# A change to a kernel

A Trainium2 kernel in raw Bass. Each change is traced through the code before it is run; then its result is given, and at the end why.

## The inputs

From the reference program:

~~~python
kernel_name = 'mk_gps_d2_gnn_r8_4cd7da'
~~~

The reference program's inputs, by name, type and shape:

~~~text
x: float32 [1024, 512]
src: int32 [33792]
dst: int32 [33792]
edge_attr_64: float32 [33792, 64]
L0_gnn_Wq: float32 [512, 512]
L0_gnn_bq: float32 [512]
L0_gnn_Wk: float32 [512, 512]
L0_gnn_bk: float32 [512]
L0_gnn_Wv: float32 [512, 512]
L0_gnn_bv: float32 [512]
L0_mix_w_qkv: float32 [512, 1536]
L0_mix_w_out: float32 [512, 512]
L0_mix_b_out: float32 [512]
L0_ffn_switch_w: float32 [16, 512]
L0_ffn_switch_b: float32 [16]
L0_ffn_expert_w: float32 [16, 512, 512]
L0_ffn_expert_b: float32 [16, 512]
L1_gnn_u: float32 [1, 16]
L1_gnn_W1: float32 [576, 1024]
L1_gnn_b1: float32 [1024]
L1_gnn_W2: float32 [1024, 512]
L1_gnn_b2: float32 [512]
L1_mix_base_centers: float32 [8, 16, 64]
L1_mix_center_deltas: float32 [8, 16, 64]
L1_mix_log_scales: float32 [8, 16]
L1_mix_log_amps: float32 [8, 16]
L1_mix_movement_scale_param: float32 [1]
L1_mix_temperature: float32 [1]
L1_mix_qkv_w: float32 [1536, 512]
L1_mix_out_w: float32 [512, 512]
L1_ffn_router_w: float32 [64, 512]
L1_ffn_w1: float32 [256, 512]
L1_ffn_b1: float32 [256]
L1_ffn_w2: float32 [512, 256]
L1_ffn_b2: float32 [512]
~~~

## The kernel

This version passes the check below. Parts that the changes do not touch are left out, as marked.

~~~python
from contextlib import ExitStack
import numpy as np
import concourse.bass as bass
from concourse import mybir
F32 = mybir.dt.float32
F32R = mybir.dt.float32r
I32 = mybir.dt.int32
BF16 = mybir.dt.bfloat16
U32 = mybir.dt.uint32
U16 = mybir.dt.uint16
I16 = mybir.dt.int16
ALU = mybir.AluOpType
ACT = mybir.ActivationFunctionType
AX = mybir.AxisListType.X
P = 128
N = 1024
D = 512
T = N // P
C = D // P
HALF = N // 2
TH = T // 2
# ... lines 22 to 24 left out
NCH = EDGES // CHUNK
# ... lines 26 to 35 left out
LOADS = 4
EDGE_RING = LOADS * 4
# ... lines 38 to 43 left out
E2 = 64
CAP2 = 512
HID = 1024
FFN = 256
HEADS = 8
PAIRS = HEADS // 2
HD = D // HEADS
# ... lines 51 to 56 left out
BIG = 3.0e38
ATT_SCALE = float(1.0 / np.sqrt(np.float32(D)))
MIX_SCALE = 1.0 / float(np.sqrt(HD)) / N
K_ID, K_TRI, K_IOTA, K_ONE = 0, 128, 256, 384
K_TOK, K_REV16, K_REV64, K_LOQ, K_LOK, K_CUP, K_CDN = 512, 520, 536, 600, 601, 602, 668
# ... lines 62 to 116 left out
    for step in routed_attention_steps():
# ... lines 118 to 137 left out
        for th in range(2):
# ... lines 139 to 146 left out
    for step in splat_steps():
# ... lines 148 to 157 left out
    for step in attention_steps():
        if step[0] in ("mT", "oU", "oT"):
# ... lines 160 to 167 left out
        elif step in LAST_BANKS:
            add(*step, bank=LAST_BANKS[step])
    return jobs
def routed_attention_steps():
    between = {(5, 1): [("xT", 1, 0), ("xT", 1, 1)], (6, 0): [("xT", 1, 2), ("xT", 1, 3)],
               (7, 0): [("lT", 0, 0)], (8, 0): [("rt0", 0)]}
    steps = []
# ... lines 175 to 183 left out
F_ORDER = [(0, 0), (1, 0), (0, 1), (1, 1)]
ROUTED = 2
# ... lines 186 to 190 left out
def splat_steps():
    steps = []
    for c in range(PAIRS + 1):
        logits = [("L", c - 1, it, jh) for it in range(T) for jh in range(2)] if c else []
# ... lines 195 to 201 left out
        for i, (job, count) in enumerate(zip(work, behind)):
            steps.append(job)
            steps += logits[:count]
            logits = logits[count:]
# ... lines 206 to 210 left out
    for step in splat_steps():
# ... lines 212 to 214 left out
        if step[0] in ("p", "V1", "mT"):
# ... lines 216 to 227 left out
def attention_steps():
    steps = []
    lag = 3
    for n in range(UNITS + lag):
        if n < UNITS:
            steps.append(("E", n))
        if n >= lag and (n - lag) % T == 0 and n >= lag + 2 * T and (n - lag) // T - 2 != 2 * PAIRS - 3:
            steps.append(("oT", (n - lag) // T - 2))
        if n >= lag:
            steps.append(("O", n - lag))
        if n == 1:
            steps.append(("mT", PAIRS - 1))
        group, place = divmod(n - lag, T)
        if group > 0 and place == 2:
            steps.append(("oU", group - 1))
        if group > 0 and place == 3:
            steps.append(("oN", group - 1))
        if group == 2 * PAIRS - 1 and place == 4:
            steps.append(("oT", group - 1))
# ... lines 247 to 262 stand in the diff
           ("W2b", 1, ("HW", 0, 1, 3)), ("Lq", 0, ("H", 1, 1, 3)), ("Lk", 1, ("HW", 1, 1, 3)),
           ("Lv", 0, ("p", "q", 3, 1)), ("Lo", 1, ("p", "k", 3, 1)), ("F", 0, ("O", 7, 1))]
ROW_LOADS = [(0, 2), (2, 8), (8, 16)]
GROUPS = [((0, 2), (2, 4), (4, 6), (6, 8)), ((0, 4), (4, 7), (7, 8)), ((0, 2), (2, 4), (4, 8)), ((0, 4), (4, 7), (7, 8))]
def build(nc, a):
    jobs = plan_jobs()
    index = {name: i for i, (name, _) in enumerate(jobs)}
    assert len(index) == len(jobs)
    bank_of = dict(jobs)
# ... lines 272 to 275 left out
    windex = {name: i for i, (name, _, _) in enumerate(WEIGHTS)}
    stage_of, place_of, loads = {}, {}, [0] * 4
    for name, _, _ in WEIGHTS:
        stage_of[name] = {"W1a": 2, "W2a": 3, "F": 0}.get(name, (loads[0] + loads[1]) % 2)
# ... lines 280 to 283 left out
    with ExitStack() as ctx:
        def sb(name, shape, dt=F32):
            return ctx.enter_context(nc.sbuf_tensor(name, shape, dt))
        def f32(ap):
            return ap[:].bitcast(F32)
        def sem(name):
            return ctx.enter_context(nc.semaphore(name))
        xn = sb("xn", [P, T, D])
        arena_at = -(-nc.sbuf_base // 32) * 32
        arena = sb("arena", [P, 4 * T * D + 6 * P])
        wraw_at = -(-nc.sbuf_base // 32) * 32
        wraw = sb("wraw", [P, 2, C * D])
        slot = [sb(f"slot{i}", [P, 2, C, D], F32R) for i in range(4)]
        xT = [sb(f"xT{i}", [P, 2, C, HALF], F32R) for i in range(2)]
# ... lines 298 to 302 left out
        rowa, rowb = rows[:, 0:D], rows[:, D:2 * D]
# ... lines 304 to 307 left out
        bank = ctx.enter_context(nc.psum_tensor("bank", [P, 8, 512], F32))
        iota = kst[:, K_IOTA:K_IOTA + P]
        ident = kst[:, K_ID:K_ID + P]
        tri = kst[:, K_TRI:K_TRI + P]
        ones = kst[:, K_ONE:K_ONE + P]
        edges = arena[:, 0:EDGE_RING * EK * EA].rearrange("p (c k d) -> p c k d", k=EK, d=EA)
        AW = T * D
        xres = arena[:, 0:AW].rearrange("p (t d) -> p t d", t=T)
# ... lines 316 to 323 left out
        VW = T * HEADS * (HD + 1)
# ... lines 325 to 332 left out
        big6 = arena[:, AW:AW + 8 * D].rearrange("p (r t e) -> p r t e", r=8, t=T)
        csquare = gath[:, 0, :]
        flat = xn[:, :, :].rearrange("p t d -> p (t d)")
# ... lines 336 to 356 left out
        staging = [wraw[:, 0, :], wraw[:, 1, :]] + [xn[:, TH * i:TH * (i + 1), :].rearrange("p t d -> p (t d)") for i in range(2)]
# ... lines 358 to 373 left out
        mv = cols[:, 48:64].rearrange("p (t s) -> p t s", t=T)
        rstd = cols[:, 64:72]
        c_a, c_b, c_c, c_d, c_e, c_f, c_g, c_h = (cols[:, 72 + 8 * i:80 + 8 * i] for i in range(8))
# ... lines 377 to 380 left out
        bias_hl = nc.alloc_sbuf_tensor_at("bias_hl", [P, 2, 2 * C], F32R, offset=arena_at + 4 * (AW + D))
        bias_product, bias_sum = cols[:, 88:92], cols[:, 92:93]
        f1c = cols[:, 168:170]
        means = cols[:, 160:168]
        negc = cols[:, 173:174]
        sbrow = sb("sbrow", [P, EXPERTS])
# ... lines 387 to 394 stand in the diff
        rwT = dstf[:, :, :].rearrange("p c k -> p (c k)")[:, 0:C * E2].rearrange("p (c e) -> p c e", c=C)
        par = dstf[:, :, :].rearrange("p c k -> p (c k)")[:, 192:192 + 10 * PAIRS].rearrange("p (r c) -> p r c", c=PAIRS)
        mx = key[:, 8 * T:12 * T].bitcast(F32).rearrange("p (c b t) -> p c b t", c=2, b=2)
        def dram(name, shape, dt=F32):
            return nc.dram_tensor(name, shape, dt, kind="Internal").ap()
# ... lines 400 to 402 left out
        mdram = dram("row_maxima", (PAIRS, 2, 2, N))
        mm_done = sem("mm_done")
        evicted = [sem(f"evicted{b}") for b in range(8)]
        hi_done = sem("hi_done")
        w_in = [sem(f"w_in{i}") for i in range(4)]
        w_hi = sem("w_hi")
        w_split = sem("w_split")
# ... lines 410 to 437 left out
        std_ready = sem("std_ready")
        xn_ready = sem("xn_ready")
        masked = sem("masked")
        exp_done = sem("exp_done")
        chain = sem("vector_chain")
        achain = sem("scalar_chain")
        logit_ready = sem("logit_ready")
        router_hi = sem("router_hi")
        router_split = sem("router_split")
        lexp_done = sem("lexp_done")
        onehot_ready = sem("onehot_ready")
# ... lines 449 to 462 left out
        rowb_in = sem("rowb_in")
# ... lines 464 to 478 left out
        p_lo = sem("p_lo")
        p_used = sem("p_used")
        m_stored = sem("m_stored")
        m_in = sem("m_in")
        o_ready = sem("o_ready")
# ... lines 484 to 489 stand in the diff
        out_sent = sem("out_sent")
        def side_number(step):
            _, side, c, th = step
            return 4 * c + 2 * "qk".index(side) + th
        def side_step(kind, i):
            return (kind, "qk"[i // 2 % 2], i // 4, i % 2)
        def finished(eng, *name):
            eng.wait_ge(mm_done, index[name] + 1)
        def emptied(eng, *name):
            eng.wait_ge(evicted[bank_of[name]], turn_of[name] + 1)
        def group_number(layer, g):
            return sum(len(x) for x in GROUPS[:layer]) + g
        def at(*name):
            return bank[:, bank_of[name], :]
# ... lines 504 to 554 left out
        def mirror(eng, v, copy):
            for part_ in range(2):
# ... lines 557 to 561 left out
                ins.then_inc(evicted[bank_of[("GT", part_, v)]], 1)
# ... lines 563 to 578 left out
        def _(sp):
            xv = a["x"].rearrange("(t p) d -> p t d", p=P)
            for i in range(4):
                sp.dma_start(xn[:, 2 * i:2 * i + 2, :], xv[:, 2 * i:2 * i + 2, :]).then_inc(x_in[i], 16)
# ... lines 583 to 620 left out
            def load_edges(j):
                lo = EDGE_RING // LOADS * j
                hi = min(lo + EDGE_RING // LOADS, NCH)
# ... lines 624 to 650 left out
            sp.dma_start(xres, a["x"].rearrange("(t p) d -> p t d", p=P)).then_inc(xres_in, 16)
            finished(sp, "segT", 1)
            sp.dma_start(rowa, a["L0_gnn_bv"].rearrange("(a d) -> a d", a=1).to_broadcast([P, D])).then_inc(rows_in, 16)
            sp.dma_start(rowb, a["L0_mix_b_out"].rearrange("(a d) -> a d", a=1).to_broadcast([P, D])).then_inc(rows_in, 16)
# ... lines 655 to 658 left out
            def load_rows(group):
                lo, hi = ROW_LOADS[group]
                rows = f32(slot[2 + lo // 8])[0:CAPR, :, :, :].rearrange("p v c d -> p (v c) d")[:, lo % 8:lo % 8 + hi - lo, :]
                sp.dma_start(rows, xbuf[lo * CAPR:hi * CAPR].rearrange("(e p) d -> p e d", p=CAPR)).then_inc(xb_in[group], 16)
# ... lines 663 to 670 left out
            sp.dma_start(par[:, 8, 0:1], a["L1_mix_movement_scale_param"].rearrange("(a b) -> a b", a=1).to_broadcast([P, 1])).then_inc(par_in, 16)
            sp.dma_start(par[:, 8, 1:2], a["L1_mix_temperature"].rearrange("(a b) -> a b", a=1).to_broadcast([P, 1])).then_inc(par_in, 16)
            sp.wait_ge(bias_added, 1)
            sp.dma_start(rowa, a["L1_gnn_b2"].rearrange("(a d) -> a d", a=1).to_broadcast([P, D])).then_inc(rowa_in, 16)
            sp.dma_start(rowb, a["L1_ffn_b2"].rearrange("(a d) -> a d", a=1).to_broadcast([P, D])).then_inc(rowb_in, 16)
# ... lines 676 to 702 left out
            sp.wait_ge(w_split, windex["Lo"] + 1)
            sp.dma_start(rwT, a["rwT"].rearrange("(c p) e -> p c e", p=P)).then_inc(rw_in, 16)
            ov = a["out"].rearrange("(t p) d -> t p d", p=P)
            for t in range(T):
                sp.wait_ge(y_ready, t + 1)
                sp.dma_start(ov[t], xres[:, t, :]).then_inc(out_sent, 16)
            sp.wait_ge(out_sent, 16 * T)
        @blk.gpsimd
        def _(pool):
# ... lines 712 to 716 left out
            pool.dma_start(base.rearrange("p v c -> p c v"), spand.rearrange("(a c) v -> a c v", a=1).to_broadcast([P, NCH, SPANS])).then_inc(base_in, 16)
            pool.wait_ge(buf_cleared, 16)
            for t in range(T):
                pool.wait_ge(route_ready, 1 + t // TH)
                pool.wait_ge(xn_ready, T + t + 1)
                pool.indirect_dma_start(xbuf, bass.IndirectOffsetOnAxis(ap=idx[:, 0, t:t + 1], axis=0),
                                        xn[:, t, :], None).then_inc(rows_sent, 16)
            for e in range(EXPERTS):
                if e >= 4:
                    emptied(pool, "eY", e - 4)
                pool.dma_start(eb[e % 4], a["L0_ffn_expert_b"][e:e + 1].to_broadcast([CAPR, D])).then_inc(eb_in[e % 4], 16)
# ... lines 728 to 735 left out
            pool.wait_ge(xn_ready, 3 * T)
            for t in range(T):
                pool.tensor_tensor(xres[:, t, :], xres[:, t, :], xn[:, t, :], ALU.add).then_inc(rows_added, 1)
                pool.wait_ge(rows_added, 2 * t + 1)
                pool.tensor_tensor(xres[:, t, :], xres[:, t, :], rowa, ALU.add).then_inc(rows_added, 1)
            for i in range(4 * PAIRS):
                pool.wait_ge(sq_hi, i + 1)
                pool.tensor_tensor(split_sq[:, i % 4, 1], raw_sq[:, i % 4], f32(split_sq[:, i % 4, 0]), ALU.subtract).then_inc(sq_lo, 1)
            pool.wait_ge(w_split, windex["Lv"] + 1)
            pool.wait_ge(sq_lo, 4 * PAIRS)
            pool.memset(f32(lone_keys)[64:128], 0.0).then_inc(keys_zeroed, 1)
            pool.wait_ge(keys_zeroed, 1)
            for c in range(PAIRS):
                finished(pool, "L", c, T - 1, 1)
                if c >= 2:
                    finished(pool, "E", 2 * T * (c - 1) - 1)
                both = slot[3][0:64, c // 2, 2 * (c % 2):2 * (c % 2) + 2, :].rearrange("p a i -> p (a i)")
# ... lines 753 to 759 stand in the diff
        @blk.tensor
        def _(pe):
            def open_bank(*name):
                if turn_of[name]:
                    pe.wait_ge(evicted[bank_of[name]], turn_of[name])
                return at(*name)
            def close(ins):
                ins.then_inc(mm_done, 1)
            def mm3(out, L, R, start, stop, **kw):
                pe.matmul(out, L[1], R[0], start=start, stop=False, **kw)
                pe.matmul(out, L[0], R[0], start=False, stop=False, **kw)
                return pe.matmul(out, L[0], R[1], start=False, stop=stop, **kw)
            def turn_rows(layer, t):
                pe.wait_ge(xn_ready, layer * T + t + 1)
# ... lines 774 to 781 left out
            def product(name, L, R, ks=C, waits=None):
# ... lines 783 to 790 left out
            def last_router_logits():
                for th in range(2):
                    for t in range(th * TH, (th + 1) * TH):
                        turn_rows(3, t)
                    pe.wait_ge(router_split, 2)
# ... lines 796 to 828 left out
            pe.wait_ge(w_split, windex["mWk"] + 1)
# ... lines 830 to 834 left out
            pe.wait_ge(w_split, windex["mWv"] + 1)
# ... lines 836 to 842 left out
            pe.wait_ge(w_split, windex["mWo"] + 1)
# ... lines 844 to 846 left out
            pe.wait_ge(w_split, windex["mWqT"] + 1)
# ... lines 848 to 853 left out
            pe.wait_ge(w_split, windex["WqT"] + 1)
# ... lines 855 to 857 left out
            def key_weight(k):
                if k == 0:
                    pe.wait_ge(half_split, 1)
                elif k == TWO:
                    pe.wait_ge(w_split, windex["WkT"] + 1)
# ... lines 863 to 1020 left out
            for hh in range(2):
                for th in range(2):
                    pe.wait_ge(w_split, windex[("W1a", "W1b")[hh]] + 1)
# ... lines 1024 to 1036 left out
                    pe.wait_ge(w_split, windex[("W2a", "W2b")[hh]] + 1)
# ... lines 1038 to 1050 left out
            def logits(step):
# ... lines 1052 to 1069 left out
            for step in splat_steps():
                if step[0] == "p":
                    _, side, c, th = step
                    n = "qk".index(side)
                    if c == 0:
                        pe.wait_ge(w_split, windex[("Lq", "Lk")[n]] + 1)
                    product(step, lambda k: sl(n, k, c * P, c * P + P), lambda k: hl(xT[th], k))
                elif step[0] == "d2":
# ... lines 1078 to 1080 left out
                    o = open_bank(*step)
                    pe.matmul(o, onesblk[:, :], split_sq[:, i % 4, 0, 1], start=True, stop=False)
                    pe.matmul(o, onesblk[:, :], split_sq[:, i % 4, 1, 1], start=False, stop=False)
                    close(mm3(o, [at_[:, c, :] for at_ in centers], [split_sq[:, i % 4, v, 0] for v in range(2)], False, True))
                elif step[0] == "L":
                    logits(step)
                elif step[0] == "mT":
                    turn_maxima(step)
                elif step[0] == "V1":
                    if step[1] == 0:
# ... lines 1091 to 1097 stand in the diff
                if step == ("E", 1):
                    emptied(pe, "V1", 5)
                if step == ("O", 0):
                    for t in range(T):
                        emptied(pe, "V1", t)
                    pe.wait_ge(vone_set, 1)
                if step[0] == "mT":
                    turn_maxima(step)
                elif step[0] == "oU":
                    g = step[1]
                    for b in range(2):
                        emptied(pe, "O", g, b)
# ... lines 1110 to 1146 left out
                elif step[0] == "X3":
                    t = step[1]
                    if t == 0:
                        pe.wait_ge(w_split, windex["Lo"] + 1)
# ... lines 1151 to 1158 left out
                elif step[0] == "lT":
                    th = step[2]
                    pe.wait_ge(router_split, 2)
                    for t in range(th * TH, (th + 1) * TH):
                        emptied(pe, "xT", 3, t)
                    o = open_bank(*step)
                    for k in range(C):
                        ins = mm3(o[0:E2, :], hl(rwP, k), hl(xT[th], k), k == 0, k == C - 1)
                    close(ins)
                elif step[0] == "rt1":
                    o = open_bank("rt1")
                    for t in range(T):
                        if t % TH == 0:
                            emptied(pe, "lT", 1, t // TH)
                        ins = pe.transpose(o[:, t * E2:(t + 1) * E2], lT[1][:, chunk(t)], ident[0:E2, 0:E2])
                    close(ins)
                elif step[0] == "F1":
# ... lines 1176 to 1192 stand in the diff
        def used(eng, n):
            if last_of_group(n):
                finished(eng, "O", n // T, 1)
            else:
                eng.wait_ge(p_used, n // T * (T - 1) + n % T + 1)
# ... lines 1198 to 1203 left out
        def _(act):
            steps = [0]
            def link(ins):
                steps[0] += 1
                ins.then_inc(achain, 1)
                act.wait_ge(achain, steps[0])
            def split_weight(name):
                i = windex[name]
                _, s, after = WEIGHTS[i]
                act.wait_ge(w_in[stage_of[name]], 16 * (place_of[name] + (2 if name == "F" else 1)))
                if after:
                    finished(act, *after)
                act.activation(slot[s][:, 0, :, :].rearrange("p c d -> p (c d)"), staging[stage_of[name]], ACT.Copy).then_inc(w_hi, 1)
            def hi(name, **kw):
                (h, _), src = target(name)
                finished(act, *name)
                act.activation(h, src, kw.pop("func", ACT.Copy), **kw).then_inc(hi_done, 1)
            def deviation(layer, g):
                w = slice(*GROUPS[layer][g])
                act.wait_ge(var_ready, group_number(layer, g) + 1)
                act.activation(rstd[:, w], rstd[:, w], ACT.Sqrt).then_inc(std_ready, 1)
# ... lines 1225 to 1251 left out
            act.wait_ge(w_in[stage_of["WkT"]], 16 * (place_of["WkT"] + 1))
            raw = staging[stage_of["WkT"]].rearrange("p (c d) -> p c d", c=C)
            act.activation(slot[2][:, 0, 0:TWO, :], raw[:, 0:TWO], ACT.Copy).then_inc(half_hi, 1)
            act.activation(slot[2][:, 0, TWO:C, :], raw[:, TWO:C], ACT.Copy).then_inc(w_hi, 1)
            def copy_edges(r, ring):
                act.activation(ecopy[:, r, :, 0:EA], edges[:, ring], ACT.Copy).then_inc(edges_copied, 1)
            emptied(act, "R")
            def middle(i, name):
# ... lines 1260 to 1269 left out
                elif name[0] == "S":
                    _, it, jh = name
                    if (it, jh) == (0, 0):
                        split_weight("Wv")
                        act.wait_ge(small_in, 80)
                        act.activation(swP[:, 0], swT[:, :, :], ACT.Copy).then_inc(router_hi, 1)
                    finished(act, *name)
                    act.activation(scores[:, it, jh * HALF:(jh + 1) * HALF], at(*name), ACT.Identity,
                                   bias=rcol[:, it:it + 1], scale=ATT_SCALE).then_inc(evicted[bank_of[name]], 1)
# ... lines 1279 to 1300 left out
            def exponentials(t):
                act.wait_ge(masked, t + 1)
                act.activation(scores[:, t, :], scores[:, t, :], ACT.Exp, bias=c_a[:, t:t + 1],
                               accum_out=c_b[:, t:t + 1]).then_inc(exp_done, 1)
# ... lines 1305 to 1328 left out
            act.wait_ge(logit_ready, 1)
            act.activation(tail[:, 1], tail[:, 1], ACT.Exp).then_inc(lexp_done, 1)
            act.wait_ge(par_in, 64)
            act.activation(par[:, 2:4, :], par[:, 0:2, :], ACT.Exp).then_inc(par_exp, 1)
            act.activation(par[:, 9, 0:1], par[:, 8, 0:1], ACT.Exp, scale=-1.0).then_inc(par_exp, 1)
            def expert_high(e, half):
# ... lines 1335 to 1339 left out
                act.activation(slot[e % 2][:, 0, part_, :], ering[:, e % WRING, part_, :], ACT.Copy).then_inc(ew_hi, 1)
# ... lines 1341 to 1345 left out
            for e in range(EXPERTS):
# ... lines 1347 to 1349 left out
                act.activation(xbT[e % 2][:, 0], at("eT", e)[:, 0:C * CAPR].rearrange("p (c s) -> p c s", c=C), ACT.Copy).then_inc(xb_hi, 1)
# ... lines 1351 to 1377 left out
            for step in splat_steps():
                if step[0] == "p":
# ... lines 1380 to 1387 left out
                    act.activation(raw_sq[:, i % 4, 1], at(*step), ACT.Square).then_inc(evicted[bank_of[step]], 1)
                    emptied(act, *step)
                    act.activation(split_sq[:, i % 4, 0], raw_sq[:, i % 4], ACT.Copy).then_inc(sq_hi, 1)
                    if step == ("p", "q", PAIRS - 1, 1):
                        split_weight("Lv")
                elif step[0] == "d2":
# ... lines 1394 to 1400 left out
                    w = pring[:, i % 4, 0:HALF]
                    act.activation(w, at(*step), ACT.Exp,
                                   bias=par[:, 5, c:c + 1], scale=par[:, 4, c:c + 1]).then_inc(evicted[bank_of[step]], 1)
                    emptied(act, *step)
                    if side == "q":
                        link(act.activation(w, w, ACT.Identity, scale=par[:, 6, c:c + 1]))
                    act.activation(pring[:, i % 4, HALF:2 * HALF].bitcast(F32R), w, ACT.Copy).then_inc(wh_ready, 1)
                elif step[0] == "V1":
                    hi(step)
            def p_high(n):
                emptied(act, "E", n)
                if n >= 3:
                    used(act, n - 3)
# ... lines 1414 to 1419 stand in the diff
                    n = step[1]
                    finished(act, *step)
                    if n >= 3:
                        act.wait_ge(p_lo, n - 2)
                    b = bank_of[step]
                    act.activation(pexp[:, n % 3], bank[:, b:b + 2, :], ACT.Exp).then_inc(evicted[b], 1)
# ... lines 1426 to 1429 left out
                if step[0] == "O" and last_of_group(step[1]):
# ... lines 1431 to 1433 left out
                    for b in range(2):
                        finished(act, "O", g, b)
                        act.activation(otmp[:, b, :], bank[0:HD + 1, 6 + b, :], ACT.Copy).then_inc(evicted[6 + b], 1)
                if step[0] == "oT":
                    hi(step)
                if step == ("E", 3 * UNITS // 4):
                    split_weight("Lo")
                if step == ("oT", 2 * PAIRS - 1):
                    split_weight("F")
# ... lines 1443 to 1461 stand in the diff
                    act.activation(xn[:, 2 * f + th, :], at(*step), ACT.Gelu, bias=f1c[:, f:f + 1]).then_inc(evicted[bank_of[step]], 1)
                    emptied(act, *step)
                    act.activation(slot[2][:, 0, 2 * f + th, :], xn[:, 2 * f + th, :], ACT.Copy).then_inc(f_hi, 1)
        @blk.vector
        def _(dve):
            steps = [0]
            def link(ins):
                steps[0] += 1
                ins.then_inc(chain, 1)
                dve.wait_ge(chain, steps[0])
            def split_weight(name):
                i = windex[name]
                s = WEIGHTS[i][1]
                dve.wait_ge(w_hi, i + 1)
                flat = slot[s][:, :, :, :].rearrange("p v c d -> p v (c d)")
                dve.tensor_tensor(flat[:, 1], staging[stage_of[name]], f32(flat[:, 0]), ALU.subtract).then_inc(w_split, 1)
            def lo(name, bias=None, op=ALU.add):
# ... lines 1479 to 1484 left out
                ins.then_inc(evicted[bank_of[name]], 1)
# ... lines 1486 to 1488 left out
            def variance(layer, g):
                w = slice(*GROUPS[layer][g])
                dve.tensor_scalar(rstd[:, w], mv[:, w, 1], EPS, None, ALU.add).then_inc(var_ready, 1)
            def normalise(layer, g, src):
                w = slice(*GROUPS[layer][g])
                dve.wait_ge(std_ready, group_number(layer, g) + 1)
                link(dve.reciprocal(rstd[:, w], rstd[:, w]))
                for t in range(*GROUPS[layer][g]):
                    dve.tensor_scalar(xn[:, t, :], src(t), mv[:, t, 0:1], rstd[:, t:t + 1], ALU.subtract, ALU.mult).then_inc(xn_ready, 1)
# ... lines 1498 to 1515 left out
            dve.tensor_reduce(ends[:, 2:3], far, AX, ALU.max).then_inc(ends_ready, 1)
            dve.scalar_tensor_tensor(key[:, :], dsti, float(N), srci, ALU.mult, ALU.add).then_inc(keys_ready, 1)
# ... lines 1518 to 1561 left out
            ins.then_inc(evicted[bank_of[("VK",)]], 1)
# ... lines 1563 to 1715 left out
            for t in range(T):
                finished(dve, "XB", t)
                dve.tensor_tensor(xres[:, t, :], at("XB", t), xres[:, t, :], ALU.add).then_inc(evicted[bank_of[("XB", t)]], 1)
            for t in range(T - 4, T):
                emptied(dve, "XB", t)
            L, X, OH, Y, Z = (tail[:, i] for i in range(5))
            def over_e(ap, e):
                return ap.unsqueeze(2).to_broadcast([P, ap.shape[1], e])
            def over_t(lo_, e, tiles=T):
                return kst[:, lo_:lo_ + e].unsqueeze(1).to_broadcast([P, tiles, e])
            def by_tile(name):
                return at(*name)[:, 0:TH * EXPERTS].rearrange("p (t e) -> p t e", t=TH)
            def choose(th):
# ... lines 1729 to 1731 left out
                dve.tensor_tensor(L[:, w], by_tile(name), sbrow[:, :].unsqueeze(1).to_broadcast([P, TH, EXPERTS]),
                                  ALU.add).then_inc(evicted[bank_of[name]], 1)
# ... lines 1734 to 1736 left out
                if th:
                    ins.then_inc(logit_ready, 1)
# ... lines 1739 to 1741 left out
                dve.tensor_tensor(OH[:, w], Y[:, w], over_e(c_b[:, w], EXPERTS), ALU.is_equal).then_inc(onehot_ready, 1)
            def place(th):
                w = slice(th * TH, (th + 1) * TH)
                tot, cum = ("tot0", th), ("cum0", th)
                finished(dve, *cum)
                finished(dve, *tot)
                dve.wait_ge(onehot_ready, th + 1)
# ... lines 1749 to 1755 left out
                ins.then_inc(evicted[bank_of[tot]], 1)
                emptied(dve, *tot)
                dve.tensor_tensor(Z[:, w], by_tile(cum), Z[:, w], ALU.add).then_inc(evicted[bank_of[cum]], 1)
# ... lines 1759 to 1768 left out
                dve.tensor_tensor(idx[:, 0, w], c_d[:, w], c_e[:, w], ALU.add).then_inc(route_ready, 1)
            for step in routed_attention_steps():
# ... lines 1771 to 1777 left out
                elif step[0] == "AV":
# ... lines 1779 to 1782 left out
                    dve.scalar_tensor_tensor(xres[:, s, :], at("AV", s), c_d[:, s:s + 1], xres[:, s, :], ALU.mult, ALU.add).then_inc(evicted[bank_of[("AV", s)]], 1)
# ... lines 1784 to 1791 left out
                elif step[0] == "xT":
                    if step[2] == T - 1:
                        normalise(1, 2, lambda t: xres[:, t, :])
# ... lines 1795 to 1799 left out
            place(1)
            dve.tensor_copy(idx[:, 1, :], c_g).then_inc(route_ready, 1)
            dve.wait_ge(lexp_done, 1)
            link(dve.tensor_reduce(c_c, X, AX, ALU.add))
            link(dve.reciprocal(c_c, c_c))
# ... lines 1805 to 1819 stand in the diff
                dve.tensor_tensor(slot[e % 2][:, 1, part_, :], ering[:, e % WRING, part_, :], f32(slot[e % 2][:, 0, part_, :]),
                                  ALU.subtract).then_inc(ew_split, 1)
            def rows_low(e):
                dve.wait_ge(xb_hi, e + 1)
                dve.tensor_tensor(xbT[e % 2][:, 1], at("eT", e)[:, 0:C * CAPR].rearrange("p (c s) -> p c s", c=C), f32(xbT[e % 2][:, 0]),
                                  ALU.subtract).then_inc(evicted[bank_of[("eT", e)]], 1)
# ... lines 1826 to 1828 left out
            for t in range(T):
                dve.scalar_tensor_tensor(xres[:, t, :], xn[:, t, :], c_e[:, t:t + 1], xres[:, t, :], ALU.mult, ALU.add).then_inc(res_ready, 1)
# ... lines 1831 to 1846 left out
            for e in range(EXPERTS + 1):
# ... lines 1848 to 1853 left out
                if e > 0:
# ... lines 1855 to 1859 left out
                    dve.tensor_tensor(ey[y % Y_RING], at("eY", y)[0:CAPR, :], eb[y % 4], ALU.add).then_inc(evicted[bank_of[("eY", y)]], 1)
            split_weight("W1a")
            split_weight("W2a")
            for g in range(2):
                finished(dve, "aggT", g)
                dve.tensor_copy(aggT[0:EA, g * HALF:(g + 1) * HALF], at("aggT", g)[0:EA, :]).then_inc(evicted[bank_of[("aggT", g)]], 1)
# ... lines 1866 to 1868 left out
            def routed(t):
                dve.wait_ge(gathered[t], 16)
                dve.scalar_tensor_tensor(xres[:, t, :], gath[:, t, :], c_d[:, t:t + 1], xres[:, t, :], ALU.mult, ALU.add).then_inc(res_ready, 1)
# ... lines 1872 to 1894 left out
            for hh in range(2):
                for th in range(2):
# ... lines 1897 to 1905 left out
                    for t in range(TH):
# ... lines 1907 to 1913 left out
                        dve.tensor_tensor(xres[:, s, :], at(*name), xres[:, s, :], ALU.add).then_inc(evicted[bank_of[name]], 1)
                    if hh == 0 and th == 0:
# ... lines 1916 to 1923 left out
                        flat = cblk.rearrange("p c r -> p (c r)")
                        link(dve.tensor_tensor(csquare, flat, flat, ALU.mult))
                        link(dve.tensor_copy(centers[0][:, :, :], cblk))
                        dve.tensor_tensor(centers[1][:, :, :], cblk, f32(centers[0]), ALU.subtract).then_inc(blk_ready, 1)
# ... lines 1928 to 1931 left out
            dve.scalar_tensor_tensor(par[:, 5, :], at("csq")[:, 0:PAIRS], 0.25, par[:, 4, :], ALU.mult, ALU.mult).then_inc(evicted[bank_of[("csq",)]], 1)
# ... lines 1933 to 1942 left out
            def maxima(step):
# ... lines 1944 to 1949 left out
                dve.scalar_tensor_tensor(mneg[1], o, -1.0, f32(mneg[0]), ALU.mult, ALU.subtract).then_inc(evicted[0], 1)
            for step in vector_order():
# ... lines 1952 to 1955 left out
                elif step[0] == "L":
# ... lines 1957 to 1959 left out
                    dve.tensor_reduce(mxh[:, c % 2, jh, :, it:it + 1], bank[:, b:b + 2, :], AX, ALU.max).then_inc(evicted[b], 1)
# ... lines 1961 to 1973 left out
            def normalise_head(g, b):
# ... lines 1975 to 1977 left out
                r = c_a[:, b * TH:(b + 1) * TH]
                link(dve.reciprocal(r.unsqueeze(2), o[:, :, HD:HD + 1]))
                h = 2 * c + b
                ins = dve.tensor_tensor(xn[:, ih * TH:(ih + 1) * TH, h * HD:(h + 1) * HD], o[:, :, 0:HD],
                                        r.unsqueeze(2).to_broadcast([P, TH, HD]), ALU.mult)
                if b == 0:
                    link(ins)
                else:
                    ins.then_inc(evicted[0], 1)
# ... lines 1987 to 2014 stand in the diff
                    used(dve, n - 3)
                if n == 0:
                    finished(dve, "V1", T - 1)
                dve.tensor_copy(psplit(n % 3, 0)[:, 0, :], pexp[:, n % 3, 0, :]).then_inc(p_hi[0], 1)
            def p_low(n):
                dve.wait_ge(p_hi[0], n + 1)
                dve.wait_ge(p_hi[1], n + 1)
                dve.tensor_tensor(psplit(n % 3, 1), pexp[:, n % 3], f32(psplit(n % 3, 0)), ALU.subtract).then_inc(p_lo, 1)
            for step in attention_steps():
                if step[0] == "mT":
                    maxima(step)
                elif step[0] in ("oU", "oN"):
                    normalise_head(step[1], int(step[0] == "oN"))
                elif step[0] == "oT":
                    lo(step)
# ... lines 2030 to 2040 stand in the diff
                        p_low(step[1] - 1)
                    if step[1] == UNITS - 1:
# ... lines 2043 to 2081 stand in the diff
SHAPES = [("x", (N, D), F32), ("src_chunks", (P, IDS), I32), ("dst_chunks", (P, IDS), I32),
          ("dst_rows", (NCH, CHUNK), I32), ("edge_attr_64", (EDGES, EA), F32),
          ("L0_gnn_Wv", (D, D), F32), ("bq_col", (P, C), F32), ("bk_col", (P, C), F32), ("L0_gnn_bv", (D,), F32),
          ("L0_mix_w_qkv", (D, 3 * D), F32), ("L0_mix_w_out", (D, D), F32), ("L0_mix_b_out", (D,), F32),
          ("L0_ffn_switch_b", (EXPERTS,), F32), ("L0_ffn_expert_b", (EXPERTS, D), F32),
          ("L1_gnn_W1", (D + EA, HID), F32), ("L1_gnn_b1", (HID,), F32), ("L1_gnn_W2", (HID, D), F32),
# ... lines 2088 to 2091 left out
          ("rwT", (D, E2), F32), ("w1T", (D, FFN), F32), ("w2T", (FFN, D), F32),
          ("splat_par", (P, 2, PAIRS), F32), ("splat_ctr", (P, 2, PAIRS, SPLATS), F32)]
# ... lines 2094 to 2134 left out
~~~

## The check

Each version is built for the chip and then run in the instruction-level simulator with its race detector on. The run must end, and the outputs must be finite and agree with the reference within bounds. A version can fail by a data race, a semaphore race, a deadlock, NaN or inf, wrong values, a read of memory that it has not written, or a refusal by the build. The simulator fills memory that was never written with NaN and refuses most reads of bytes that still belong to an earlier tile.

## Change 1, to the kernel above

~~~diff
--- before.py
+++ after.py
@@ -247,16 +247,16 @@
         if n == UNITS + lag - 2:
             steps.append(("oT", 2 * PAIRS - 3))
     return steps + [("X3", 0), ("oU", 2 * PAIRS - 1), ("oN", 2 * PAIRS - 1), ("X3", 1), ("X3", 2), ("oT", 2 * PAIRS - 1)] + [
-        ("X3", t) for t in range(3, T - 1)] + last_steps()
+        ("X3", t) for t in range(3, T - 2)] + last_steps()
 def last_steps():
-    steps = [("xT", 3, t) for t in range(TH)] + [("X3", T - 1)]
-    steps += [("xT", 3, t) for t in range(TH, T - 1)] + [("lT", 1, 0), ("xT", 3, T - 1), ("F1", 0, 0), ("lT", 1, 1), ("rt1",)]
-    steps += [("F1", 1, 0), ("F1", 0, 1), ("F1", 1, 1)] + [("F2", t) for t in range(4)] + [("cum1",), ("tot1",)]
-    return steps + [("F2", t) for t in range(4, T)]
-LAST_BANKS = {("xT", 3, 0): 6, ("xT", 3, 1): 7, ("xT", 3, 2): 0, ("xT", 3, 3): 1, ("xT", 3, 4): 6, ("xT", 3, 5): 7,
-              ("xT", 3, 6): 0, ("lT", 1, 0): 1, ("xT", 3, 7): 2, ("F1", 0, 0): 3, ("lT", 1, 1): 4, ("rt1",): 6,
-              ("F1", 1, 0): 7, ("F1", 0, 1): 0, ("F1", 1, 1): 1, ("F2", 0): 2, ("F2", 1): 3, ("F2", 2): 4, ("F2", 3): 5,
-              ("cum1",): 6, ("tot1",): 7, ("F2", 4): 0, ("F2", 5): 1, ("F2", 6): 6, ("F2", 7): 7}
+    steps = [("xT", 3, 0), ("xT", 3, 1), ("X3", T - 2), ("xT", 3, 2), ("xT", 3, 3), ("X3", T - 1), ("lT", 1, 0)]
+    steps += [("xT", 3, t) for t in range(TH, T)] + [("F1", 0, 0), ("lT", 1, 1), ("F1", 1, 0), ("rt1",)]
+    steps += [("F1", 0, 1), ("F1", 1, 1)] + [("F2", t) for t in range(2)] + [("cum1",)]
+    return steps + [("F2", t) for t in range(2, T)]
+LAST_BANKS = {("xT", 3, 0): 6, ("xT", 3, 1): 7, ("xT", 3, 2): 0, ("xT", 3, 3): 1, ("lT", 1, 0): 2, ("xT", 3, 4): 3,
+              ("xT", 3, 5): 6, ("xT", 3, 6): 7, ("xT", 3, 7): 0, ("F1", 0, 0): 1, ("lT", 1, 1): 4, ("F1", 1, 0): 2,
+              ("rt1",): 3, ("F1", 0, 1): 5, ("F1", 1, 1): 6, ("F2", 0): 7, ("F2", 1): 0, ("cum1",): 2, ("F2", 2): 1,
+              ("F2", 3): 4, ("F2", 4): 5, ("F2", 5): 6, ("F2", 6): 3, ("F2", 7): 7}
 WEIGHTS = [("mWk", 1, None), ("mWv", 3, None), ("mWo", 1, ("GK", 0)), ("mWqT", 3, ("VK",)),
            ("WqT", 0, ("M", 3)), ("WkT", 2, ("B", 3)), ("Wv", 3, ("Q", 3, 1)),
            ("W1a", 0, ("eY", EXPERTS - 2)), ("W2a", 1, ("eY", EXPERTS - 1)), ("W1b", 0, ("H", 0, 1, 3)),
@@ -387,8 +387,16 @@
         swT = sb("swT", [P, C, EXPERTS])
         swP = sb("swP", [P, 2, C, EXPERTS], F32R)
         mneg = [key[0:2 * T, 12 * T:12 * T + P].bitcast(F32R), swP[0:2 * T].rearrange("p v c e -> p (v c e)")]
-        b2_fr = slot[1][:, 0, 0, :]
-        one_fr = slot[1][:, 0, 1, 0:P]
+        b2_rows = nc.alloc_sbuf_tensor_at("b2_rows", [P, D + P], F32R, offset=arena_at + 4 * (AW + 2 * VW + 8 * HALF))
+        b2_fr = b2_rows[:, 0:D]
+        one_fr = b2_rows[:, D:D + P]
+        top8 = big6[:, 0, :, 0:8]
+        where8 = big6[:, 1, :, 0:8].bitcast(U32)
+        picked = big6[:, 2, :, 0:2]
+        hot_first, hot_second, hot_both, hot_coded, hot_kept = (
+            arena[:, AW + 3 * D + i * D // 2:AW + 3 * D + (i + 1) * D // 2].bitcast(BF16) for i in range(5))
+        tri16, one16 = (arena[:, AW + 6 * D + i * P // 2:AW + 6 * D + (i + 1) * P // 2].bitcast(BF16) for i in range(2))
+        exp_dump = big6[:, 7]
         rwP = slot[3][:, :, :, 0:E2]
         lT = [wraw[0:(EXPERTS, E2)[n], 1, 0:N] for n in range(2)]
         lone_keys = nc.alloc_sbuf_tensor_at("lone_keys", [P, 2, N], F32R, offset=wraw_at + 4 * C * D)
@@ -484,6 +492,11 @@
         gelu_done = sem("gelu_done")
         f_hi = sem("f_hi")
         f_ready = sem("f_ready")
+        f_late = sem("f_ready_second_half")
+        b2_filled = sem("b2_filled")
+        b2_copied = sem("b2_copied")
+        router_consts = sem("router_consts")
+        scale_ready = sem("scale_ready")
         b2_split = sem("b2_split")
         rw_in = sem("rw_in")
         y_ready = sem("y_ready")
@@ -753,7 +766,20 @@
                 pool.tensor_copy(lone_keys[0:64, c % 2, :], both.bitcast(F32)).then_inc(keys_copied, 1)
                 pool.wait_ge(keys_copied, c + 1)
                 pool.memset(both.bitcast(F32), 0.0).then_inc(keys_alone, 1)
-            for n, (f, th) in enumerate(F_ORDER):
+            pool.wait_ge(rowb_in, 16)
+            pool.memset(f32(one_fr), 1.0).then_inc(b2_filled, 1)
+            pool.memset(f32(b2_fr), 0.0).then_inc(b2_filled, 1)
+            pool.wait_ge(b2_filled, 2)
+            pool.tensor_copy(b2_fr[0:1, :], rowb[0:1, :]).then_inc(b2_copied, 1)
+            pool.tensor_copy(b2_fr[32:33, :], rowb[32:33, :]).then_inc(b2_copied, 1)
+            pool.wait_ge(b2_copied, 2)
+            pool.tensor_tensor(b2_fr[32:33, :], rowb[32:33, :], f32(b2_fr[32:33, :]), ALU.subtract).then_inc(b2_split, 1)
+            pool.wait_ge(b2_split, 1)
+            finished(pool, "O", 2 * PAIRS - 1, 1)
+            pool.tensor_copy(tri16, tri).then_inc(router_consts, 1)
+            pool.tensor_copy(one16, ones).then_inc(router_consts, 1)
+            pool.wait_ge(router_consts, 2)
+            for n, (f, th) in enumerate(F_ORDER[:2]):
                 i = 2 * f + th
                 pool.wait_ge(f_hi, n + 1)
                 pool.tensor_tensor(slot[2][:, 1, i, :], xn[:, i, :], f32(slot[2][:, 0, i, :]), ALU.subtract).then_inc(f_ready, 1)
@@ -1091,7 +1117,6 @@
                         pe.wait_ge(w_split, windex["Lv"] + 1)
                     product(step, lambda k: xt(step[1], k), lambda k: sl(0, k))
             fw = slot[0][:, :, :, :].rearrange("p v c d -> p v (c d)")
-            ohs = big6[:, 4].rearrange("p t e -> p (t e)")
             for step in attention_steps():
                 if step[0] in ("E", "oU", "oT"):
                     open_bank(*step)
@@ -1176,17 +1201,24 @@
                     _, f, th = step
                     pe.wait_ge(w_split, windex["F"] + 1)
                     product(step, lambda k: hl(fw, slice(k * FFN + f * P, k * FFN + f * P + P)), lambda k: hl(xT[th], k))
-                elif step[0] in ("cum1", "tot1"):
+                elif step[0] == "cum1":
+                    pe.wait_ge(router_consts, 2)
                     pe.wait_ge(onehot_ready, ROUTED + 1)
-                    close(pe.matmul(open_bank(*step), tri if step[0] == "cum1" else ones, ohs, start=True, stop=True))
+                    o = open_bank(*step)
+                    pe.matmul(o, tri16, hot_both, start=True, stop=False)
+                    for s in range(1, T):
+                        ins = pe.matmul(o[:, s * E2:T * E2], one16, hot_both[:, 0:(T - s) * E2], start=False, stop=s == T - 1)
+                    close(ins)
                 elif step[0] == "F2":
                     t = step[1]
                     pe.wait_ge(b2_split, 1)
                     o = open_bank(*step)
                     pe.matmul(o, one_fr, b2_fr, start=True, stop=False)
                     for k in range(2):
-                        if t % TH == 0:
-                            pe.wait_ge(f_ready, F_ORDER.index((k, t // TH)) + 1)
+                        if t == 0:
+                            pe.wait_ge(f_ready, k + 1)
+                        elif t == TH:
+                            pe.wait_ge(f_late, k + 1)
                         ins = mm3(o, hl(slot[2], 2 * k + t // TH, chunk(t % TH)), hl(fw, slice(C * FFN + k * D, C * FFN + (k + 1) * D)),
                                   False, k == 1)
                     close(ins)
@@ -1414,6 +1446,11 @@
                 if n == 0:
                     finished(act, "V1", T - 1)
                 act.activation(psplit(n % 3, 0)[:, 1, :], pexp[:, n % 3, 1, :], ACT.Copy).then_inc(p_hi[1], 1)
+            def normalised(g):
+                act.wait_ge(scale_ready, g + 1)
+                for t in range(*GROUPS[3][g]):
+                    act.activation(xn[:, t, :], xres[:, t, :], ACT.Identity, bias=c_h[:, t:t + 1],
+                                   scale=rstd[:, t:t + 1]).then_inc(xn_ready, 1)
             act.wait_ge(st_ready, 4 * PAIRS)
             for step in attention_steps():
                 if step[0] == "E":
@@ -1443,19 +1480,26 @@
                     act.wait_ge(rw_in, 16)
                     act.activation(rwP[:, 0], rwT, ACT.Copy).then_inc(router_hi, 1)
                     deviation(3, 0)
+                    normalised(0)
+                if step == ("X3", T - 1):
+                    normalised(1)
+                    deviation(3, 2)
+                    normalised(2)
                 if step[0] == "xT":
-                    if step[2] == T - 2:
-                        deviation(3, 2)
-                    hi(step)
                     if step[2] == TH - 1:
                         deviation(3, 1)
+                    hi(step)
                 if step[0] == "lT":
                     th = step[2]
                     finished(act, *step)
                     act.activation(lT[1][:, th * HALF:(th + 1) * HALF], at(*step)[0:E2, :], ACT.Copy).then_inc(evicted[bank_of[step]], 1)
                 if step == ("rt1",):
                     act.wait_ge(logit_ready, 2)
-                    act.activation(big6[:, 1], big6[:, 1], ACT.Exp).then_inc(lexp_done, 1)
+                    for t in range(T):
+                        ins = act.activation(exp_dump[:, t], at("rt1")[:, t * E2:(t + 1) * E2], ACT.Exp, bias=c_a[:, t:t + 1],
+                                             accum_out=c_c[:, t:t + 1])
+                    ins.then_inc(evicted[bank_of[("rt1",)]], 1)
+                    act.activation(c_e, c_b, ACT.Exp).then_inc(lexp_done, 1)
                 if step[0] == "F1":
                     _, f, th = step
                     finished(act, *step)
@@ -1805,15 +1849,6 @@
             dve.wait_ge(route_ready, 3)
             link(dve.tensor_tensor(c_d, c_f, c_c, ALU.mult))
             link(dve.tensor_tensor(c_e, c_h, c_c, ALU.mult))
-            def before(Z, tot, cum, n):
-                for t in range(1, T):
-                    ins = dve.tensor_tensor(Z[:, t, :], tot[:, t - 1, :], Z[:, t - 1, :], ALU.add)
-                    if t < T - 1:
-                        link(ins)
-                ins.then_inc(evicted[bank_of[("tot" + n,)]], 1)
-                emptied(dve, "tot" + n)
-                dve.tensor_tensor(Z, cum, Z, ALU.add).then_inc(evicted[bank_of[("cum" + n,)]], 1)
-                emptied(dve, "cum" + n)
             def expert_low(e, half):
                 part_ = slice(2 * half, 2 * half + 2)
                 dve.wait_ge(ew_hi, 2 * e + half + 1)
@@ -1987,28 +2022,30 @@
                     emptied(dve, "oU", g)
                     dve.sem_inc(o_ready, 1)
             def attention_out(t):
-                if t == T - 1:
-                    normalise(3, 1, lambda t: xres[:, t, :])
                 finished(dve, "X3", t)
                 dve.tensor_tensor(xres[:, t, :], at("X3", t), xres[:, t, :], ALU.add).then_inc(evicted[bank_of[("X3", t)]], 1)
                 emptied(dve, "X3", t)
                 link(moments(t, xres[:, t, :]))
                 if t in (3, 6, 7):
                     variance(3, (3, 6, 7).index(t))
-                if t == 4:
-                    normalise(3, 0, lambda t: xres[:, t, :])
-                    split_weight("F")
-                if t == 5:
-                    dve.wait_ge(router_hi, 2)
-                    dve.tensor_tensor(rwP[:, 1], rwT, f32(rwP[:, 0]), ALU.subtract).then_inc(router_split, 1)
-            def last_bias():
-                dve.wait_ge(rowb_in, 16)
-                finished(dve, "X3", T - 1)
-                link(dve.memset(f32(one_fr), 1.0))
-                link(dve.memset(f32(b2_fr), 0.0))
-                link(dve.tensor_copy(b2_fr[0:1, :], rowb[0:1, :]))
-                link(dve.tensor_copy(b2_fr[32:33, :], rowb[32:33, :]))
-                dve.tensor_tensor(b2_fr[32:33, :], rowb[32:33, :], f32(b2_fr[32:33, :]), ALU.subtract).then_inc(b2_split, 1)
+                if t == 3:
+                    scales(0)
+                if t in (4, 5):
+                    flat = slot[0][:, :, :, :].rearrange("p v c d -> p v (c d)")
+                    w = slice((t - 4) * 2 * D, (t - 3) * 2 * D)
+                    dve.wait_ge(w_hi, windex["F"] + 1)
+                    ins = dve.tensor_tensor(flat[:, 1, w], staging[stage_of["F"]][:, w], f32(flat[:, 0, w]), ALU.subtract)
+                    if t == 5:
+                        ins.then_inc(w_split, 1)
+                        dve.wait_ge(router_hi, 2)
+                        dve.tensor_tensor(rwP[:, 1], rwT, f32(rwP[:, 0]), ALU.subtract).then_inc(router_split, 1)
+                if t == T - 1:
+                    scales(2)
+            def scales(g):
+                w = slice(*GROUPS[3][g])
+                dve.wait_ge(std_ready, group_number(3, g) + 1)
+                link(dve.reciprocal(rstd[:, w], rstd[:, w]))
+                dve.scalar_tensor_tensor(c_h[:, w], mv[:, w, 0], -1.0, rstd[:, w], ALU.mult, ALU.mult).then_inc(scale_ready, 1)
             def p_high(n):
                 emptied(dve, "E", n)
                 if n >= 3:
@@ -2030,11 +2067,9 @@
                 elif step[0] == "X3":
                     attention_out(step[1])
                 elif step[0] == "xT":
-                    if step[2] == T - 1:
-                        normalise(3, 2, lambda t: xres[:, t, :])
+                    if step[2] == TH - 1:
+                        scales(1)
                     lo(step)
-                    if step[2] == T - 1:
-                        last_bias()
                 if step[0] == "E":
                     p_high(step[1])
                     if step[1] >= 1:
@@ -2043,39 +2078,40 @@
                         p_low(UNITS - 1)
                 if step == ("E", 3 * UNITS // 4):
                     split_weight("Lo")
-            L, X, O1, O2, OS, Y, Z, W = (big6[:, i] for i in range(8))
+            logits = at("rt1").rearrange("p (t e) -> p t e", t=T)
+            def by_expert(hot):
+                return hot.rearrange("p (t e) -> p t e", t=T)
             finished(dve, "rt1")
-            dve.tensor_copy(L, at("rt1").rearrange("p (t e) -> p t e", t=T)).then_inc(evicted[bank_of[("rt1",)]], 1)
-            emptied(dve, "rt1")
-            link(dve.tensor_reduce(c_a, L, AX, ALU.max))
-            dve.tensor_tensor(X, L, over_e(c_a, E2), ALU.subtract).then_inc(logit_ready, 1)
-            def first_of(oh, logits, greatest):
-                link(dve.tensor_tensor(oh, logits, over_e(greatest, E2), ALU.is_equal))
-                link(dve.tensor_tensor(Y, oh, over_t(K_REV64, E2), ALU.mult))
-                link(dve.tensor_reduce(c_b, Y, AX, ALU.max))
-                link(dve.tensor_tensor(oh, Y, over_e(c_b, E2), ALU.is_equal))
-            first_of(O1, L, c_a)
-            link(dve.scalar_tensor_tensor(W.rearrange("p t e -> p (t e)"), O1.rearrange("p t e -> p (t e)"), -BIG,
-                                          L.rearrange("p t e -> p (t e)"), ALU.mult, ALU.add))
-            link(dve.tensor_reduce(c_c, W, AX, ALU.max))
-            first_of(O2, W, c_c)
-            dve.tensor_tensor(OS, O1, O2, ALU.add).then_inc(onehot_ready, 1)
+            for t in range(T):
+                ins = dve.max(top8[:, t, :], logits[:, t, :])
+            link(ins)
+            link(dve.tensor_scalar(c_a.unsqueeze(2), top8[:, :, 0:1], -1.0, None, ALU.mult))
+            dve.tensor_tensor(c_b.unsqueeze(2), top8[:, :, 1:2], top8[:, :, 0:1], ALU.subtract).then_inc(logit_ready, 1)
+            for t in range(T):
+                ins = dve.max_index(where8[:, t, :], top8[:, t, :], logits[:, t, :])
+            link(ins)
+            link(dve.tensor_scalar(picked, where8[:, :, 0:2], -1.0, float(E2), ALU.mult, ALU.add))
+            for k, hot in enumerate((hot_first, hot_second)):
+                link(dve.tensor_tensor(by_expert(hot), over_t(K_REV64, E2), picked[:, :, k:k + 1].to_broadcast([P, T, E2]), ALU.is_equal))
+            dve.tensor_tensor(hot_both, hot_first, hot_second, ALU.add).then_inc(onehot_ready, 1)
+            dve.wait_ge(onehot_ready, ROUTED + 1)
+            link(dve.tensor_tensor(hot_coded, hot_both, hot_second, ALU.add))
             dve.wait_ge(lexp_done, 2)
-            link(dve.tensor_reduce(c_d, X, AX, ALU.add))
-            link(dve.reciprocal(c_d, c_d))
-            link(dve.tensor_tensor(Y, X, O2, ALU.mult))
-            link(dve.tensor_reduce(c_e, Y, AX, ALU.add))
-            link(dve.tensor_tensor(c_e, c_e, c_d, ALU.mult))
+            link(dve.reciprocal(c_c, c_c))
+            for n, (f, th) in enumerate(F_ORDER):
+                if th:
+                    i = 2 * f + th
+                    dve.wait_ge(f_hi, n + 1)
+                    dve.tensor_tensor(slot[2][:, 1, i, :], xn[:, i, :], f32(slot[2][:, 0, i, :]), ALU.subtract).then_inc(f_late, 1)
             finished(dve, "cum1")
-            finished(dve, "tot1")
-            link(dve.memset(Z[:, 0, :], 0.0))
-            before(Z, at("tot1").rearrange("p (t e) -> p t e", t=T), at("cum1").rearrange("p (t e) -> p t e", t=T), "1")
-            for oh, prob in ((O1, c_d), (O2, c_e)):
-                link(dve.tensor_tensor(Y, Z, oh, ALU.mult))
-                link(dve.tensor_reduce(c_f, Y, AX, ALU.add))
-                link(dve.tensor_scalar(c_f, c_f, float(CAP2), None, ALU.is_lt))
-                link(dve.tensor_tensor(prob, prob, c_f, ALU.mult))
-            link(dve.tensor_tensor(c_d, c_d, c_e, ALU.add))
+            dve.scalar_tensor_tensor(hot_kept, at("cum1"), float(CAP2), hot_coded, ALU.is_lt, ALU.mult).then_inc(evicted[bank_of[("cum1",)]], 1)
+            emptied(dve, "cum1")
+            link(dve.tensor_reduce(c_f, by_expert(hot_kept), AX, ALU.add))
+            link(dve.tensor_scalar(c_g, c_f, 1.5, None, ALU.is_ge))
+            link(dve.scalar_tensor_tensor(c_f, c_g, -2.0, c_f, ALU.mult, ALU.add))
+            link(dve.tensor_tensor(c_e, c_g, c_e, ALU.mult))
+            link(dve.tensor_tensor(c_d, c_f, c_e, ALU.add))
+            link(dve.tensor_tensor(c_d, c_d, c_c, ALU.mult))
             for t in range(T):
                 finished(dve, "F2", t)
                 dve.scalar_tensor_tensor(xres[:, t, :], at("F2", t), c_d[:, t:t + 1], xres[:, t, :], ALU.mult, ALU.add).then_inc(y_ready, 1)
~~~

### Trace

1. The diff in order.
   - Last steps and `LAST_BANKS`: X3 stops at T-3 in the list, `tot1` goes, and banks are reassigned for xT, lT, F1, rt1, cum1 and F2.
   - Buffers: `b2_rows` moves to the arena tail; `top8`, `where8`, `picked`, five bf16 hot arrays, `tri16`, `one16` and `exp_dump` are laid over big6.
   - Semaphores: `f_late`, `b2_filled`, `b2_copied`, `router_consts`, `scale_ready`.
   - Pool: builds the bias rows and bf16 constants, and subtracts for the first two F1 pieces only.
   - Tensor: cum1 becomes nine-term prefix work in bf16; F2 waits on `f_ready` or `f_late`.
   - Scalar: `normalised`, rt1 exponentials straight from PSUM.
   - Vector: `scales`, split F weight, top-8 router, new gate arithmetic.

2. Space of the arena views. AW = 8·512 = 4096 and VW = 8·8·65 = 4160. `b2_rows` starts at 4096 + 8320 + 4096 = 16512 floats and takes 640, ending at 17152. The arena has 4·4096 + 768 = 17152, so it ends exactly at the edge. The hot arrays run from AW+3D to AW+5.5D, `tri16`/`one16` from AW+6D for 128 floats, and `exp_dump` is AW+7D to AW+8D. None overlap `top8` (row 0), `where8` (row 1) or `picked` (row 2).

3. Could the Pool constants overwrite values that PE still reads? `finished(pool, "O", 2 * PAIRS - 1, 1)` precedes `pool.tensor_copy(tri16, tri)`, so the last O matmul is done before the region is written. cum1 then has `pe.wait_ge(router_consts, 2)`. Ordered. The earlier owners of the last 640 arena columns are in omitted lines.

4. Bias rows. Both memsets raise `b2_filled` to 2, the copies wait for 2, the copies raise `b2_copied` to 2, the subtract waits for 2, and F2 waits for `b2_split` 1. Rows 0 and 32 of `rowb` are covered by `rowb_in` 16. All reads have a writer.

5. Does the normalisation chain cycle? GROUPS[3] is (0,4), (4,7), (7,8).
   - DVE at X3 3 posts variance 0, then `scales(0)` waits for the std that ACT's `deviation(3, 0)` gives; ACT then waits for `scale_ready` 1.
   - X3 6 posts variance 1. ACT at xT 3 runs `deviation(3, 1)` before `hi`; DVE at xT 3 runs `scales(1)` before `lo`. ACT at X3 7 runs `normalised(1)`, `scale_ready` 2 being already due.
   - DVE at X3 7 posts variance 2, then waits for the std; ACT's `deviation(3, 2)` supplies it, then `normalised(2)`.
   Each wait names something earlier in the partner's order, and PE needs tile 4 only after X3 7. No cycle here.

6. The F1 pieces. The issue order (0,0), (1,0), (0,1), (1,1) equals `F_ORDER`, so `f_hi` 1 and 2 feed Pool's i = 0 and 2, and `f_hi` 3 and 4 feed DVE's i = 1 and 3. F2 at t = 0 needs `f_ready` 1 then 2; at t = 4 it needs `f_late` 1 then 2. DVE does these before waiting for cum1, and their F1 jobs precede F2 on PE. Counts agree.

7. Router arithmetic. For s = 1..7, `o[:, s * E2:T * E2]` adds ones times tiles 0..T-s-1, which gives each tile all earlier tiles; the first matmul covers all 512 columns with `start=True`. Code 1 marks the first expert and 2 the second, the kept sum is 0 to 3, and `c_g` and `c_f` recover both flags. The gate is (first + second·exp(l2−l1))/sum. The values are right.

8. rt1 has two readers. After `logit_ready` 2, ACT's Exp reads bank 3 while DVE's `max_index` reads the same bank. The Trainium skill's PSUM page says two engines reading one bank and quadrant together collide on the chip. No printed wait separates them. No bytes change under either reader, however, so a memory race needs a checker that counts two reads; this remains a possibility. The refill of bank 3 by F2 6 comes after cum1, whose `onehot_ready` wait follows `max_index`, so the overwrite is ordered.

9. Bank turns, by hand, using `if turn_of[name]: pe.wait_ge(evicted[bank_of[name]], turn_of[name])`.
   - Bank 2: lT(1,0), F1(1,0), cum1; ACT evicts the first two and DVE's `hot_kept` line the third.
   - Bank 1: xT 3, F1(0,0), F2 2; bank 4: lT(1,1), F2 3; bank 5: F1(0,1), F2 4; bank 6: xT 0, xT 5, F1(1,1), F2 5; bank 3: xT 4, rt1, F2 6; bank 0: xT 2, xT 7, F2 1. Every job before the last has an evict by `lo` or ACT.
   - Bank 7: xT 1, xT 6, F2 0, F2 7. xT 1 and xT 6 are evicted by `lo`. F2 0 is followed in the same bank by F2 7.

10. Who evicts F2 0? Its only consumer is `dve.scalar_tensor_tensor(xres[:, t, :], at("F2", t), ...).then_inc(y_ready, 1)`. It raises `y_ready`, which only the output DMA loop waits on; `evicted[7]` is not touched. In the old table the eight F2 jobs held eight different banks, each the last job there, so no eviction was owed.

11. Could the wait still be met? The computation of `turn_of` is in omitted lines, but `emptied` waits for `turn_of + 1` and each job posts one increment, so a turn is the count of earlier jobs in that bank. Let r be the jobs of bank 7 before xT 1. After xT 6 the semaphore stands at r+2. F2 0 opens at r+2 and passes; F2 7 has turn r+3 and needs r+3. No later line increments `evicted[7]`.

12. Following it: PE issues F2 1, cum1, F2 2 to F2 6, then waits for `evicted[7]`. DVE takes F2 0 to F2 6, raising `y_ready` to 7, then waits in `finished(dve, "F2", 7)`. SP stores seven tiles and waits for `y_ready` 8. ACT and Pool have nothing left to post, so the stop is permanent on every schedule.

13. Ranking: the rt1 read overlap in step 8 is only possible as a fault, since both accesses are reads. The bank 7 shortage is certain. The forecast is that the run stops with PE at F2 7, `evicted[7]` one short.

Verdict before the run: it deadlocks (chance of passing: 4 in 100).

### Result

The version failed with a data race.

~~~text
PsumBankConflict: PSUM bank conflict (core 0): Activation READ(bank) and the earlier DVE READ(bank) both use PSUM bank 3, partitions 0-31, and nothing orders them: the earlier instruction is DVE instruction #1190 and engine Activation is only synchronized with DVE instructions through #1182.
Prior Instruction I-10876 : DVE MaxIndex out=[dt.uint32@arena_set+5056:[[17152, 128], [1, 8]]] in=[dt.float32@arena_set+4544:[[17152, 128], [1, 8]], dt.float32@bank_set+1984:[[4096, 128], [1, 64]]]  update:S[vector_chain]++1
Current Instruction I-7024 : ACT Activation wait:S[logit_ready]>=2 out=[dt.float32@arena_set+7680:[[17152, 128], [1, 64]], dt.float32@cols_set+88:[[176, 128], [1, 1]]] in=[dt.float32@bank_set+1536:[[4096, 128], [1, 64]], dt.float32@cols_set+72:[[176, 128], [1, 1]], 1, 0] func=ActivationFunctionType.Exp 
~~~

## Trying a fix

Step 8 found it: the message's DVE #1190 is the last `max_index` on bank 3, while `logit_ready` covers only #1182. Moving that post after the index reads orders both readers. Steps 9 to 11 name the hidden stop: bank 7 owes F2 7 an eviction; bank 2, released by `hot_kept`, does not.

~~~diff
--- before.py
+++ after.py
@@ -257,5 +257,5 @@
               ("xT", 3, 5): 6, ("xT", 3, 6): 7, ("xT", 3, 7): 0, ("F1", 0, 0): 1, ("lT", 1, 1): 4, ("F1", 1, 0): 2,
               ("rt1",): 3, ("F1", 0, 1): 5, ("F1", 1, 1): 6, ("F2", 0): 7, ("F2", 1): 0, ("cum1",): 2, ("F2", 2): 1,
-              ("F2", 3): 4, ("F2", 4): 5, ("F2", 5): 6, ("F2", 6): 3, ("F2", 7): 7}
+              ("F2", 3): 4, ("F2", 4): 5, ("F2", 5): 6, ("F2", 6): 3, ("F2", 7): 2}
 WEIGHTS = [("mWk", 1, None), ("mWv", 3, None), ("mWo", 1, ("GK", 0)), ("mWqT", 3, ("VK",)),
            ("WqT", 0, ("M", 3)), ("WkT", 2, ("B", 3)), ("Wv", 3, ("Q", 3, 1)),
@@ -2086,9 +2086,9 @@
                 ins = dve.max(top8[:, t, :], logits[:, t, :])
             link(ins)
-            link(dve.tensor_scalar(c_a.unsqueeze(2), top8[:, :, 0:1], -1.0, None, ALU.mult))
-            dve.tensor_tensor(c_b.unsqueeze(2), top8[:, :, 1:2], top8[:, :, 0:1], ALU.subtract).then_inc(logit_ready, 1)
             for t in range(T):
                 ins = dve.max_index(where8[:, t, :], top8[:, t, :], logits[:, t, :])
             link(ins)
+            link(dve.tensor_scalar(c_a.unsqueeze(2), top8[:, :, 0:1], -1.0, None, ALU.mult))
+            dve.tensor_tensor(c_b.unsqueeze(2), top8[:, :, 1:2], top8[:, :, 0:1], ALU.subtract).then_inc(logit_ready, 1)
             link(dve.tensor_scalar(picked, where8[:, :, 0:2], -1.0, float(E2), ALU.mult, ALU.add))
             for k, hot in enumerate((hot_first, hot_second)):
~~~

Each DVE read of rt1 now precedes `logit_ready` 2, so the Activation reads of bank 3 follow them, and DVE needs nothing from Activation to reach that post. F2 7 becomes the fourth of the last jobs in bank 2, after lT, F1 and cum1, each of which posts an eviction. Counts of `chain` and `logit_ready` stay equal. The remaining risk is an arena overlap or bank use in left-out lines that the early stop hid. Chance of passing: 80 in 100.

The patched version passed the check.

The run confirms that the two edits together pass the check; the patched version was not run on a chip. The moved `logit_ready` post cures the bank conflict by ordering both readers, and gives up the overlap of Scalar's Exp with `max_index`. The bank 2 hunk was not tested alone, and no run showed the stop at `F2` 7. "DVE needs nothing from Activation" holds only after `finished(dve, "rt1")`: rt1 itself needs Scalar's `lT` copies.

## Why change 1 failed

The deciding rule is in the Trainium skill's PSUM page and in the message: two engines on one bank and quadrant conflict when nothing orders them, reads against reads included. Before the change Vector alone read the bank, with `dve.tensor_copy(L, ...)`, and Exp read `big6`.

A chip would be harmed when the reads overlap: the page reports Scalar-read with Vector-read raising `PSUM_COLLISION` on 20 of 20 executes, with mostly wrong data for colliding readers.

The trace in hindsight. Step 8 found the pair and cited the bank rule, then let it go: "No bytes change under either reader, however, so a memory race needs a checker that counts two reads". The page's rule covers reads against reads. Step 13 repeated the error by calling this fault only possible, and its forecast of a stop at `F2` 7 is not what the run reported.

The missing eviction in steps 10 to 12 agrees with the printed lines, though how `turn_of` is computed is left out. It is a likely second fault that comes after the rt1 reads, and no run tested it alone. The patched version does not have it: `("F2", 7): 2` follows `cum1`, whose reader raises `evicted`.

Step 1 also miscounts: cum1 has eight matmuls, one with `tri16` and seven with `one16`, not nine terms.

To carry over. When a change makes one engine read a PSUM bank directly instead of an SBUF copy, list every instruction of another engine that reads or writes that bank in the same 32-partition quadrant, and find the wait that orders each against the new read. Two unordered reads conflict too, whether or not they touch the same bytes.
